# A change to a kernel

A Trainium2 kernel in raw Bass. Each change is traced through the code before it is run; then its result is given, and at the end why.

## The inputs

From the reference program:

~~~python
kernel_name = 'mk_decoder_preln_d1_seqx_r4_23ee3c'
~~~

The reference program's inputs, by name, type and shape:

~~~text
x: float32 [4, 512, 512]
ctx_512: float32 [4, 512, 128]
L0_attn_weight_qkv: float32 [3072, 512]
L0_attn_weight_proj: float32 [512, 2048]
L0_ffn_gate_w: float32 [8, 512]
L0_ffn_w1: float32 [8, 352, 512]
L0_ffn_w2: float32 [8, 352, 512]
L0_ffn_w3: float32 [8, 512, 352]
L0_ffn_sw1: float32 [704, 512]
L0_ffn_sw2: float32 [704, 512]
L0_ffn_sw3: float32 [512, 704]
~~~

## The kernel

This version passes the check below. Parts that the changes do not touch are left out, as marked.

~~~python
from collections import namedtuple
from contextlib import ExitStack
import concourse.bass as bass
from concourse import mybir
P = 128
ALU = mybir.AluOpType
ACT = mybir.ActivationFunctionType
AX_X = mybir.AxisListType.X
F32 = mybir.dt.float32
F32R = mybir.dt.float32r
BF16 = mybir.dt.bfloat16
BATCH, SEQ, HID = 4, 512, 512
TOK_TILES = SEQ // P
TILES = BATCH * TOK_TILES
KC = HID // P
GROUPS, QPG, D = 4, 4, 128
NPROJ = QPG + 2
EPS = 1e-5
MASKED = -3.0e38
ATT_SCALE = float(D) ** -0.5
PROJ_ORDER = [QPG, QPG + 1, 0, 1, 2, 3]
UNITS = QPG * TOK_TILES
class Count:
    def __init__(self, sem, start=0):
        self.sem, self.start, self.n = sem, start, 0
    def mark(self, ins):
        ins.then_inc(self.sem, 1)
        self.n += 1
        return self.start + self.n
# ... lines 30 to 45 stand in the diff
        plan = side_work(b, first, last)
        for s in range(UNITS + (3 if b == BATCH - 1 and last else 0)):
            start = [op for op, at in START_CROSS if at == (b, s)] if last else []
            ops += start[0:1]
# ... lines 50 to 68 stand in the diff
    return op[0] == "turn" or (op[0] == "chain" and op[1] == "vt")
FIRST, MIDDLE, LAST = (True, False), (False, False), (False, True)
STEPS = {place: attention_steps(*place) for place in (FIRST, MIDDLE, LAST)}
N_CHAIN = sum(map(is_chain, STEPS[MIDDLE]))
N_TURN = sum(map(is_turn, STEPS[MIDDLE]))
N_UNIT, N_HEAD, N_QKV, N_SPLIT = BATCH * UNITS, BATCH * QPG, BATCH * NPROJ, NPROJ + QPG
assert N_CHAIN % 2 == 0 and N_TURN % 2 == 0 and N_HEAD % 2 == 0
def walk(place):
    c, t, k = (TOK_TILES, 1, 0) if place == FIRST else (0, 0, 0)
    for op in STEPS[place]:
        yield op, c, t, k
        c += is_chain(op)
# ... lines 81 to 93 stand in the diff
    p = PROJ_ORDER[piece]
    return slice(p * P, (p + 1) * P)
def unit_of(u):
    return u // UNITS % BATCH, u // TOK_TILES % QPG, u % TOK_TILES
def products(pe, dst, pairs):
    for n, (lhs, rhs) in enumerate(pairs):
        last = pe.matmul(dst, lhs, rhs, start=(n == 0), stop=(n == len(pairs) - 1))
    return last
def turned(pe, dst, src, ident):
    return pe.matmul(dst, src, ident, start=True, stop=True, is_transpose=True)
def moments(eng, count, src, st, first, n, s_var):
    for t in range(n):
        tile_moments(eng, count, src, st, first, t)
    gather_moments(eng, count, st, first, n, s_var)
def tile_moments(eng, count, src, st, first, t):
    count.mark(eng.bn_stats(st["stats"][:, first + t, :], src[:, t, :]))
def gather_moments(eng, count, st, first, n, s_var):
    tiles = slice(first, first + n)
    eng.wait_ge(count.sem, count.start + count.n)
    count.mark(eng.memset(st["nt"][:, tiles], 0.0))
    for t in range(first, first + n):
        ready = count.mark(eng.bn_aggr(st["mv"][:, t, :], st["stats"][:, t, :]))
# ... lines 116 to 127 left out
KV, XG, XD = 8, 4, 16
# ... lines 129 to 134 left out
def cross_steps(kv, m_left):
    turns = {0: ("k", 0, 2), 1: ("q", 0, 2), 2: ("m", 1, 0), 4: ("o", 0, -2), 6: ("m", 0, 1), 7: ("q", 1, 2)}
    ops = []
    s_units = iter(range(XG * TOK_TILES))
    for k in range(8):
        units = [("s", next(s_units)) for _ in range(2)] if m_left >= 1 else []
        ops += units[0:1]
        if m_left >= 0:
            ops += [("st", 2 * k + 1), ("st", 2 * k)]
        ops += units[1:]
        if k in turns and (m_left >= turns[k][2] if turns[k][0] != "o" else kv >= 2):
            ops.append(("t",) + turns[k])
        if kv >= 1 and m_left >= -1 and k % 2:
            ops.append(("pv", k // 2))
        ops.append(("end", k))
    return ops
# ... lines 151 to 155 left out
SINCE = [next(d for d in range(1, 17) if BANKS[n - d] == BANKS[n]) for n in range(16)]
# ... lines 157 to 168 left out
TOP = 2
# ... lines 170 to 182 left out
RING = 3
# ... lines 184 to 186 left out
COLUMN = {s: n for n, s in enumerate(BIG_AT + SMALL_AT)}
Step = namedtuple("Step", "x load y opens closes")
def ffn_steps():
# ... lines 190 to 193 left out
    for s in range(N_SLOT):
        for _ in range(2 if COLUMN[s] < N_BIG else 1):
            steps.append(Step(x, 2 + s, x, True, True))
# ... lines 197 to 203 left out
LOAD_FIRST = [min(i for i, s in enumerate(FFN) if s.load == n) for n in range(N_LOAD)]
LOAD_LAST = [max(i for i, s in enumerate(FFN) if s.load == n) for n in range(N_LOAD)]
X_FIRST = [min(i for i, s in enumerate(FFN) if s.x == n) for n in range(N_Y)]
X_LAST = [max(i for i, s in enumerate(FFN) if s.x == n) for n in range(N_Y)]
# ... lines 208 to 222 left out
TURNS = [("g", 0), ("x", 0)] + [("g", t) for t in range(1, EARLY_LOGITS)]
# ... lines 224 to 230 left out
def mixed_before(i):
    plan = {4: 4, 5: 8, 6: 13, 7: 18, 8: 23, 9: 28}
    return plan.get(i - TAIL_AT, 0) if i < N_FFN else TOP * TILES
def over_items(item):
    def batch(b, before, left):
        for kv in range(KV):
            item(b, kv, cross_steps(before + kv, left - kv))
    def run(eng):
# ... lines 239 to 242 left out
        for kv in range(2):
            item(BATCH, kv, cross_steps(KV, -1 - kv))
    return run
def build(nc, x, ctx_in, w_qkv_t, w_proj_t, gate_t, w1_t, w2_t, w3_t, kinds, out):
# ... lines 247 to 254 left out
    with ExitStack() as whole:
# ... lines 256 to 259 left out
        ps = whole.enter_context(nc.psum_tensor("ps", [P, 8, 512], F32))
# ... lines 261 to 277 left out
        s_wp = [sem(f"s_wp{n}") for n in range(NPROJ)]
        s_wo = sem("s_wo")
        s_wh = sem("s_wh")
        s_wl = sem("s_wl")
# ... lines 282 to 286 left out
        s_te = sem("s_te")
# ... lines 288 to 290 left out
        s_g = sem("s_g")
        s_q = sem("s_q")
        s_ql = sem("s_ql")
        s_tl = sem("s_tl")
        s_res = sem("s_res")
        S_BANK, T_BANK, O_BANK, G_BANK = 0, 2, 4, 6
# ... lines 297 to 360 left out
        wh = sba("wh", [P, KC, NPROJ * P], F32R)
        woh = sba("woh", [P, QPG, HID], F32R)
        with ExitStack() as come:
            w_raw = come.enter_context(nc.sbuf_tensor("w_raw", [P, KC, NPROJ * P], F32))
            wo_raw = come.enter_context(nc.sbuf_tensor("wo_raw", [P, QPG, HID], F32))
        wl = sba("wl", [P, KC, NPROJ * P], F32R)
        wol = sba("wol", [P, QPG, HID], F32R)
        qh = sba("qh", [P, QPG, SEQ], F32R)
        ql = sba("ql", [P, QPG, SEQ], F32R)
# ... lines 370 to 374 left out
        pth = sba("pth", [P, 4 * TOK_TILES - 3, P], F32R)
        ptl = sba("ptl", [P, 4 * TOK_TILES - 3, P], F32R)
        probs_all = sba("probs", [P, TOK_TILES * (TOK_TILES + 1) // 2 * P])
        probs = [probs_all[:, i * (i + 1) // 2 * P:(i + 1) * (i + 2) // 2 * P] for i in range(TOK_TILES)]
        ah = sba("ah", [P, QPG, SEQ], F32R)
        with ExitStack() as come:
            staged = come.enter_context(nc.sbuf_tensor("staged", [P, QPG, SEQ], F32))
        al = sba("al", [P, QPG, SEQ], F32R)
# ... lines 383 to 397 left out
        q3 = sbb("q3", [P, 2, 2, SEQ], F32R)
# ... lines 399 to 438 left out
        place = sbc("place", [P, TOP, TILES], mybir.dt.int32)
# ... lines 440 to 458 left out
        before_t = sbc("before_t", [P, P], BF16)
        ones_b = sbc("ones_b", [P, P], BF16)
        gate_s = sbc("gate_s", [P, KC, EXPERTS])
        weights_1 = block_of_weights(1)
        weights = [block_of_weights(0), weights_1, weights_2]
        w12_raw, w3_raw, w12h, w12l, w3h, w3l = ([w[k] for w in weights] for k in range(6))
        pc.close()
        gate_ps = ps[:, LOGIT, 0:EXPERTS * TILES].rearrange("p (t e) -> p t e", t=TILES)
        rank_ps = ps[:, RANK, 0:EXPERTS * (TILES + 1)]
        rows_x = nc.dram_tensor("rows_x", (SORTED, HID), F32).ap()
        rows_y = nc.dram_tensor("rows_y", (SORTED, HID), F32).ap()
        block = whole.enter_context(nc.Block())
        @block.sync
        def _(sp):
            for b in range(BATCH):
                sp.dma_start(res[:, b * TOK_TILES:(b + 1) * TOK_TILES, :], x_v[b]).then_inc(s_x[b], 16)
                if b == 0:
                    for n in range(NPROJ):
                        sp.dma_start(w_raw[:, :, columns(n)], w_v[0][:, :, columns(n)]).then_inc(s_wp[n], 16)
            sp.dma_start(wo_raw[:, :, :], wo_v[0]).then_inc(s_wo, 16)
            for g in range(GROUPS - 1):
                for n in range(NPROJ):
                    sp.wait_ge(s_g, chains_done(g, last_use(n)))
                    sp.dma_start(w_raw[:, :, columns(n)], w_v[g + 1][:, :, columns(n)]).then_inc(s_wp[n], 16)
                sp.wait_ge(s_g, chains_done(g + 1, TOK_TILES - 1))
                sp.dma_start(wo_raw[:, :, :], wo_v[g + 1]).then_inc(s_wo, 16)
            sp.wait_ge(s_q, N_QKV * GROUPS)
            sp.dma_start(ctx_s[:, :, :], ctx_v[0]).then_inc(s_ctx, 16)
            with sp.Fori(0, BATCH - 1) as b:
                sp.wait_ge(s_kc, 2 * TOK_TILES * b + 2 * TOK_TILES)
                sp.dma_start(ctx_s[:, :, :], ctx_v[b + 1]).then_inc(s_ctx, 16)
            def load_piece(which, load):
                buf = load % RING
                if 2 <= load < 2 + N_SLOT:
                    col = COLUMN[load - 2]
                    block = sp.value_load(slot_i[0:1, col:col + 1], min_val=0, max_val=EXPERTS - 1)
                else:
                    block = EXPERTS + (load if load < 2 else load - 2 - N_SLOT)
                if load >= RING:
                    last = LOAD_LAST[load - RING]
                    if which < 2:
                        sp.wait_ge((s_h1, s_h2)[which], last + 1)
                    else:
                        sp.wait_ge(s_y, last + 1)
                if which < 2:
                    sp.dma_start(w12_raw[buf][:, :, which, :], (w1_v, w2_v)[which][:, :, bass.ds(block * WIDE, WIDE)])\
                        .then_inc(s_wd[which][buf], 16)
                else:
                    sp.dma_start(w3_raw[buf][:, :, :], w3_t[bass.ds(block * WIDE, WC * P), :]
                                 .rearrange("(i p) n -> p i n", p=P)).then_inc(s_wd[which][buf], 16)
# ... lines 509 to 512 left out
            def take_rows(q):
                if q >= 4:
                    sp.wait_ge(s_ft, HEAD_TILES + q - 4 + 1)
                sp.dma_start(mixed[:, q % 4, :], rows_x[row_of(q):row_of(q) + P, :]).then_inc(s_xr[q % 4], 16)
            def keep_rows(q):
                sp.wait_ge(s_ya, q + 1)
                sp.dma_start(rows_y[row_of(q):row_of(q) + P, :], y_s[:, q % Y_RING, :]).then_inc(s_ys[q % Y_RING], 16)
            sp.wait_ge(s_zero, 1)
            sp.dma_start(rows_x.rearrange("(n p) c -> p n c", p=P),
                         w3_raw[0][:, 0:1, :].to_broadcast([P, SORTED // P, HID])).then_inc(s_blank, 16)
            for which in range(2):
                load_piece(which, 0)
            sp.wait_ge(s_blank, 16)
            load_piece(2, 0)
            sp.wait_ge(s_to, ITEMS)
            sp.dma_start(gate_s[:, :, :], gate_v).then_inc(s_gw, 16)
            for which in range(3):
                load_piece(which, 1)
            sp.wait_ge(s_tab, 1)
            sp.wait_ge(s_sort, 16 * TOP * TILES)
            for q in range(2):
                take_rows(q)
            sp.wait_ge(s_ft, HEAD_TILES)
            for which in range(3):
                load_piece(which, 2)
# ... lines 538 to 553 left out
            for b in range(2):
                sp.wait_ge(s_mix, TOP * TOK_TILES * (b + 1))
                sp.dma_start(out_v[b], res[:, b * TOK_TILES:(b + 1) * TOK_TILES, :]).then_inc(s_out, 16)
            for t in range(2 * TOK_TILES, TILES, 2):
                sp.wait_ge(s_yd, t + 2)
                sp.wait_ge(s_mix, TOP * (t + 2))
                sp.dma_start(out_v[t // TOK_TILES][:, t % TOK_TILES:t % TOK_TILES + 2, :], res[:, t:t + 2, :])\
                    .then_inc(s_out, 16)
            sp.wait_ge(s_out, 16 * (2 + TOK_TILES))
        @block.gpsimd
        def _(pool):
# ... lines 565 to 582 left out
            pool.wait_ge(s_q, N_QKV * GROUPS)
# ... lines 584 to 594 left out
            def build_keys(b, part):
# ... lines 596 to 605 left out
                for i in range(TOK_TILES):
                    pool.tensor_tensor(kc[:, i, kvs, :, XD:2 * XD].bitcast(F32R), both[i], kc[:, i, kvs, :, 0:XD],
                                       ALU.subtract).then_inc(s_kc, 1)
            def build_queries(slot, kv, value):
# ... lines 610 to 615 left out
                for i in range(TOK_TILES):
                    pool.tensor_tensor(xq[:, slot, i, :, 2 * XD:3 * XD].bitcast(F32R), src[:, i],
                                       xq[:, slot, i, :, 0:XD], ALU.subtract).then_inc(s_xq, 1)
# ... lines 619 to 621 left out
            def put_maxima(slot, pair, units, value):
# ... lines 623 to 626 left out
                pool.tensor_tensor(xq[:, slot, :, heads, X_ONE + 1].bitcast(F32R), xmax[:, slot % 2, :, heads],
                                   xq[:, slot, :, heads, X_ONE], ALU.subtract).then_inc(s_mq, 1)
# ... lines 629 to 644 left out
            def cross(b, first, last):
                for kv in range(KV):
                    m = KV * b + kv
                    if not (last and kv >= KV - 3):
# ... lines 649 to 653 left out
                    if kv == 3 and not last:
                        power_next(b)
                    if not (last and kv >= KV - 2):
# ... lines 657 to 661 left out
                    if last and 4 <= kv < 7:
                        power(kv - 4, 2 * BATCH + kv - 3)
                    if not (last and kv == KV - 1):
# ... lines 665 to 667 left out
                    if kv in (3, KV - 2) and not last:
# ... lines 669 to 671 left out
                    if not (last and kv == KV - 1):
# ... lines 673 to 710 left out
            for t in range(TILES):
                for r in range(TOP):
                    pool.indirect_dma_start(rows_x, bass.IndirectOffsetOnAxis(ap=place[:, r, t:t + 1], axis=0),
# ... lines 714 to 716 left out
            for n in range(TOP * TILES):
# ... lines 718 to 720 left out
                pool.indirect_dma_start(mixed[:, n % 8, :], None, rows_y,
                                        bass.IndirectOffsetOnAxis(ap=place[:, r, t:t + 1], axis=0))\
                    .then_inc(s_back[n % 8], 16)
        @block.tensor
        def _(pe):
            pe.wait_ge(s_cst, 8)
            def turn_tile(t):
# ... lines 728 to 730 left out
                for c in range(KC):
                    last = turned(pe, ps[:, S_BANK + t % 4, c * P:(c + 1) * P],
                                  staged[:, t % 4, c * P:(c + 1) * P], ident[:, :])
                last.then_inc(s_xt, 1)
            for t in range(TOK_TILES):
                turn_tile(t)
            def project(piece, b, bank):
                toks = slice(b * SEQ, (b + 1) * SEQ)
                products(pe, ps[:, G_BANK + bank, :],
                         [(w[:, c, columns(piece)], xx[:, c, toks])
                          for w, xx in ((wh, xh), (wl, xh), (wh, xl)) for c in range(KC)]).then_inc(s_g, 1)
            def turn_v(bank):
                for t in range(TOK_TILES):
                    last = turned(pe, ps[:, T_BANK + bank, t * P:(t + 1) * P], v_t[:, t * P:(t + 1) * P], ident[:, :])
                last.then_inc(s_t, 1)
            def scores(u):
                b, h, i = unit_of(u)
                w = (i + 1) * P
                pe.matmul(ps[:, S_BANK + u % 2, i * P:w], ident_b[:, :], mask[:, :], start=True, stop=True)
                for q, kk in ((qh, kh), (qh, kl), (ql, kh)):
                    ins = pe.matmul(ps[:, S_BANK + u % 2, 0:w], q[:, h, i * P:w], kk[:, b % 2, 0:w],
                                    start=False, stop=True, skip_group_check=True)
                ins.then_inc(s_s, 1)
            pe.wait_ge(s_xl, TOK_TILES)
            for n, behind in PROLOGUE:
                pe.wait_ge(s_wl, n + 1)
# ... lines 757 to 770 stand in the diff
                if not before:
                    pe.wait_ge(s_ql, lows_of(g, 0))
                elif before[0][0][0] == "out":
# ... lines 774 to 780 stand in the diff
                if kind == "k":
                    pe.wait_ge(s_kc, TOK_TILES)
                elif kind == "q":
                    pe.wait_ge(s_xq, TOK_TILES * (item + 1))
                else:
                    pe.wait_ge(s_mq, 1)
                if n:
                    pe.wait_ge(s_ta, n)
                for i in range(TOK_TILES):
                    src = kc[:, i, item].rearrange("p s c -> p (s c)") if kind == "k" else \
                        xq[:, item, i, 2 * which:2 * which + 2, :].rearrange("p h c -> p (h c)")
                    ins = turned(pe, ps[:, XT, i * P:(i + 1) * P], src, ident[:, :])
                ins.then_inc({"k": s_kt, "q": s_qt, "m": s_mt}[kind], 1)
            def group(g, place):
                for op, c, t, k in walk(place):
                    if op[0] == "first_t":
                        n = FIRST_TURNS.index(op[1:])
                        if n == 0:
                            pe.wait_ge(s_res, TILES * g + (BATCH - 1) * TOK_TILES + 1)
                        turn_first(op[1], op[2], op[3], n)
                    elif op[0] == "first_s":
                        h, i = score_of(op[1])
                        if op[1] == 0:
                            pe.wait_ge(s_ta, len(FIRST_TURNS))
                        if op[1] >= 2:
                            pe.wait_ge(s_xmax, op[1] - 1)
                        pe.matmul(ps[:, G_BANK + op[1] % 2, :], q3[half_of(h), 0, h // 2, i * P:(i + 1) * P],
                                  k3[half_of(h), 0, :], start=True, stop=True).then_inc(s_xs, 1)
# ... lines 809 to 815 stand in the diff
                        pe.wait_ge(s_pn, N_UNIT * g + op[1] + 1)
                        pe.wait_ge(s_tl, turns_done(g, t) - 1)
                        for j in range(op[1] % TOK_TILES + 1):
                            ins = turned(pe, ps[:, T_BANK + (1 + t) % 2, j * P:(j + 1) * P],
                                               probs[op[1] % 4][:, j * P:(j + 1) * P], ident[:, :])
                        ins.then_inc(s_t, 1)
                    elif op[0] == "pv":
                        b, h = op[1] // QPG, op[1] % QPG
                        pe.wait_ge(s_tl, turns_done(g, t))
                        for j in reversed(range(TOK_TILES)):
                            for v, p in ((vh, pth), (vl, pth), (vh, ptl)):
                                ins = pe.matmul(ps[:, O_BANK + h % 2, j * P:], v[:, b % 2, j, :],
                                                p[:, 4 * j:3 * j + TOK_TILES, :].rearrange("p i n -> p (i n)"),
                                                start=(j == TOK_TILES - 1 and (v, p) == (vh, pth)), stop=True,
                                                skip_group_check=True)
                        ins.then_inc(s_pv, 1)
                    elif op[0] == "out":
                        i, b = op[1:]
                        if i == 0:
                            pe.wait_ge(s_al, N_HEAD * g + QPG * (b + 1))
                            pe.wait_ge(s_wl, N_SPLIT * g + (N_SPLIT if b >= 0 else 0))
                            if place == LAST and b == BATCH - 1:
                                pe.wait_ge(s_xmax, XG * TOK_TILES)
                        chain_taken(g, place, c)
                        toks = slice(i * P, (i + 1) * P)
                        products(pe, ps[:, G_BANK + c % 2, :],
                                 [(a[:, h, toks], w[:, h, :])
                                  for a, w in ((ah, woh), (ah, wol), (al, woh)) for h in range(QPG)]).then_inc(s_g, 1)
# ... lines 844 to 854 stand in the diff
            with pe.Fori(1, GROUPS - 1) as g:
                group(g, MIDDLE)
            group(GROUPS - 1, LAST)
            pe.wait_ge(s_res, GROUPS * TILES + 1)
            def cross(b, kv, steps):
                m = KV * b + kv
                now, ahead2 = ("st", 0) in steps, ("t", "k", 0, 2) in steps
                taken = TA_START + TA_ITEM * m
                if isinstance(m, int) and m == ITEMS - 1:
                    taken -= 3
                start = taken
                before_is_result = not now
                for op in steps:
                    if op[0] == "t":
                        kind, which, off = op[1:]
                        if before_is_result:
                            pe.wait_ge(s_od, m - 1 if kind != "o" else m - 2)
                        else:
                            pe.wait_ge(s_ta, taken)
                        before_is_result = kind == "o"
                        taken = taken + (kind != "o")
                        slot = (kv + off) % 4
                        if kind == "k":
# ... lines 878 to 883 left out
                        elif kind in "qm":
                            if kind == "q":
                                pe.wait_ge(s_xq, TOK_TILES * m + 3 * TOK_TILES)
                            else:
                                pe.wait_ge(s_mq, 2 * (m + off) + which + 1)
                            for i in range(TOK_TILES):
                                src = xq[:, slot, i, 2 * which:2 * which + 2, :].rearrange("p h c -> p (h c)")
                                ins = turned(pe, ps[:, XT, i * P:(i + 1) * P], src, ident[:, :])
                            ins.then_inc(s_qt if kind == "q" else s_mt, 1)
# ... lines 893 to 898 left out
                    elif op[0] == "s":
# ... lines 900 to 905 left out
                        pe.matmul(ps[:, XS + BANKS[op[1]], :], q3[half_of(h), (kv + 1) % 2, h // 2, i * P:(i + 1) * P],
# ... lines 907 to 917 left out
                    elif op[0] == "pv":
                        j, before = op[1], (kv - 1) % KV
# ... lines 920 to 924 left out
                        for h in range(XG):
                            ins = pe.matmul(ps[VW * h:VW * (h + 1), XO, :], vx[:, before % 4, j, :],
# ... lines 927 to 930 left out
            turn_first("m", 0, 0, len(FIRST_TURNS))
            turn_first("q", 1, 1, len(FIRST_TURNS) + 1)
            over_items(cross)(pe)
            pe.wait_ge(s_to, ITEMS)
            def bank_of_turn(kind, n):
                at = TURNS.index((kind, n))
                if at >= 2:
                    before, m = TURNS[at - 2]
                    pe.wait_ge(s_gh if before == "g" else s_fl, m + 1)
# ... lines 940 to 1001 left out
            def results(i):
# ... lines 1003 to 1011 left out
                for a, w in ((hh, w3h), (hh, w3l), (hl, w3h)):
                    for k in range(WC):
                        rows = P if k + 1 < WC else ROWS_LAST
                        pairs.append((a[0:rows, i % 2, k, :], w[buf][0:rows, k, :]))
                for m, (lhs, rhs) in enumerate(pairs):
# ... lines 1017 to 1043 left out
        def _(act):
            act.nop().then_inc(s_exp, 1)
            act.nop().then_inc(s_te, 1)
# ... lines 1047 to 1052 left out
            def split_in(n, value):
                act.wait_ge(s_wp[n], value)
                act.copy(wh[:, :, columns(n)], w_raw[:, :, columns(n)]).then_inc(s_wh, 1)
            def take(piece, b, bank):
                name = PROJ_ORDER[piece]
                src = ps[:, G_BANK + bank, :]
                if piece == 0:
                    ins = act.copy(kh[:, b % 2, :], src)
                elif piece == 1:
# ... lines 1062 to 1065 left out
            def exponentials(g, u):
                w = (u % TOK_TILES + 1) * P
                act.wait_ge(s_max, N_UNIT * g + u + 1)
                act.activation(probs[u % 4][:, 0:w], ps[:, S_BANK + u % 2, 0:w], ACT.Exp,
                               bias=nmax[:, u % 4:u % 4 + 1], accum_out=rsum[:, u % 4:u % 4 + 1]).then_inc(s_exp, 1)
            for n in range(NPROJ):
                split_in(n, 16)
            for n, behind in PROLOGUE:
                act.wait_ge(s_g, n + 1)
                take(n, 0, n % 2).then_inc(s_q, 1)
# ... lines 1076 to 1078 left out
            act.copy(vh[:, 0, :, :], ps[:, T_BANK + 1, :].rearrange("p (j d) -> p j d", j=TOK_TILES)).then_inc(s_te, 1)
            exponentials(0, 0)
            def take_turned(kind, which, slot, value):
                act.wait_ge({"k": s_kt, "q": s_qt, "m": s_mt}[kind], value)
                dst = {"k": k3[:, slot, :], "q": q3[:, slot % 2, which, :], "m": q3m[:, which, :]}[kind]
                act.copy(dst, ps[:, XT, :]).then_inc(s_ta, 1)
            def group(g, place):
                for op, c, t, k in walk(place):
                    if op[0] == "first_t":
                        take_turned(op[1], op[2], op[3], op[3] + 1 if op[1] == "k" else 2 * op[3] + op[2] + 1)
                    elif op[0] == "score":
                        exponentials(g, op[1])
                    elif op[0] == "split_out":
# ... lines 1092 to 1094 left out
                    elif op[0] == "split_in":
                        split_in(op[1], 16 * g + 32)
                    elif op[0] == "turn":
                        i = op[1] % TOK_TILES
                        act.wait_ge(s_t, turns_done(g, t))
                        act.copy(pth[:, i:4 * i + 1:3, :],
                                 ps[:, T_BANK + (1 + t) % 2, 0:(i + 1) * P].rearrange("p (j n) -> p j n", n=P))\
                           .then_inc(s_te, 1)
                    elif op[0] == "pv":
                        act.wait_ge(s_pv, N_HEAD * g + op[1] + 1)
                        act.copy(ah[:, op[1] % QPG, :], ps[:, O_BANK + op[1] % 2, :]).then_inc(s_ah, 1)
                    elif op[0] == "chain" and is_chain(op):
                        act.wait_ge(s_g, chains_done(g, c))
                        take(piece_of(op[1]), op[2], c % 2).then_inc(s_q, 1)
                    elif op[0] == "chain":
                        act.wait_ge(s_t, turns_done(g, t))
                        act.copy(vh[:, op[2] % 2, :, :],
                                 ps[:, T_BANK + (1 + t) % 2, :].rearrange("p (j d) -> p j d", j=TOK_TILES))\
                           .then_inc(s_te, 1)
            group(0, FIRST)
            with act.Fori(1, GROUPS - 1) as g:
                group(g, MIDDLE)
            group(GROUPS - 1, LAST)
            take_turned("m", 0, 0, 1)
            take_turned("q", 1, 1, 4)
            def cross(b, kv, steps):
                m = KV * b + kv
                for op in steps:
# ... lines 1123 to 1127 left out
                    elif op[0] == "t" and op[1] != "o":
                        kind, which, off = op[1:]
                        take_turned(kind, which, (kv + off) % 4, m + off + 1 if kind == "k" else 2 * (m + off) + which + 1)
                    elif op == ("pv", TOK_TILES - 1):
# ... lines 1132 to 1146 left out
            def high_w(which, load):
                buf = load % RING
                act.wait_ge(s_wd[which][buf], 16 * (load // RING) + 16)
                if which < 2:
                    act.copy(w12h[buf][:, :, which, :], w12_raw[buf][:, :, which, :])\
                        .then_inc((s_a1, s_a2)[which], 1)
# ... lines 1153 to 1200 left out
        def _(dve):
            dve.nop().then_inc(s_res, 1)
            dve.nop().then_inc(s_tl, 1)
            count = Count(s_dve)
            def low(t):
                dve.wait_ge(s_xh, t + 1)
                cols = slice(t * P, (t + 1) * P)
                dve.tensor_tensor(xl[:, :, cols], ps[:, S_BANK + t % 4, :].rearrange("p (c n) -> p c n", c=KC),
                                  xh[:, :, cols].bitcast(F32), ALU.subtract).then_inc(s_xl, 1)
# ... lines 1210 to 1213 left out
                roots(dve, count, norm, b * TOK_TILES, TOK_TILES, s_pow, b + 1)
            def normal(dst, t):
                return dve.tensor_scalar(dst, res[:, t, :], mv[:, t, 0:1], rstd[:, t:t + 1], ALU.subtract, ALU.mult)
            def turnable(t):
                if t >= 4:
                    dve.wait_ge(s_xt, t - 3)
                normal(staged[:, t % 4, :], t).then_inc(s_xn, 1)
            def low_chain(piece, b, bank, value):
                dve.wait_ge(s_q, value)
                src = ps[:, G_BANK + bank, :]
                if piece == 0:
                    ins = dve.tensor_tensor(kl[:, b % 2, :], src, kh[:, b % 2, :].bitcast(F32), ALU.subtract)
                else:
                    h = PROJ_ORDER[piece]
                    ins = dve.scalar_tensor_tensor(ql[:, h, :], src, ATT_SCALE, qh[:, h, :].bitcast(F32), ALU.mult,
                                                   ALU.subtract)
                ins.then_inc(s_ql, 1)
            def low_values(b, bank, value):
                dve.wait_ge(s_te, value)
                dve.tensor_tensor(vl[:, b % 2, :, :], ps[:, T_BANK + bank, :].rearrange("p (j d) -> p j d", j=TOK_TILES),
                                  vh[:, b % 2, :, :].bitcast(F32), ALU.subtract).then_inc(s_tl, 1)
# ... lines 1235 to 1242 stand in the diff
                    low_chain(3, 0, 1, 4)
            def split(dst, hi, raw, value):
                dve.wait_ge(s_wh, value)
                dve.tensor_tensor(dst, raw, hi.bitcast(F32), ALU.subtract).then_inc(s_wl, 1)
            def split_in(n, value):
                split(wl[:, :, columns(n)], wh[:, :, columns(n)], w_raw[:, :, columns(n)], value)
            moments_of(0)
            roots_of(0)
            lows(0)
            for n in range(NPROJ):
                split_in(n, n + 1)
            low_chain(0, 0, 0, 1)
            moments_of(1)
            for b in range(1, BATCH):
                roots_of(b)
                if b < BATCH - 1:
                    moments_of(b + 1)
                lows(b)
            low_values(0, 1, 2)
            def maxima(g, u):
                w = (u % TOK_TILES + 1) * P
                dve.wait_ge(s_s, N_UNIT * g + u + 1)
                dve.tensor_reduce(nmax[:, u % 4:u % 4 + 1], ps[:, S_BANK + u % 2, 0:w], AX_X, ALU.max,
                                  negate=True).then_inc(s_max, 1)
            def weigh(g, u, count):
                i, w = u % 4, (u % TOK_TILES + 1) * P
                dve.wait_ge(s_exp, N_UNIT * g + u + 2)
                count.seal(dve, dve.reciprocal(rinv[:, i:i + 1], rsum[:, i:i + 1]))
                dve.tensor_scalar(probs[i][:, 0:w], probs[i][:, 0:w], rinv[:, i:i + 1], None, ALU.mult)\
                   .then_inc(s_pn, 1)
            maxima(0, 0)
            res_b = res[:, :, :].rearrange("p (b t) c -> p b t c", b=BATCH)
            def query(b, t):
                dve.tensor_scalar(xn[:, t, :], res_b[:, b, t, :], mv[:, t, 0:1], rstd[:, t:t + 1],
                                  ALU.subtract, ALU.mult).then_inc(s_xn2, 1)
            def queries(b):
                for t in range(TOK_TILES):
                    query(b, t)
            def maximum(m, slot, u, bank):
                h, i = score_of(u)
# ... lines 1283 to 1291 stand in the diff
                        moments(dve, count, res_b[:, 0], norm, 0, TOK_TILES, s_var)
                    elif op[0] == "roots":
                        roots(dve, count, norm, 0, TOK_TILES, s_pow, BATCH + 1)
                    elif op[0] == "queries":
                        dve.wait_ge(s_q, N_QKV * GROUPS)
                        queries(0)
                    elif op[0] == "first_s":
                        maximum(0, 0, op[1], G_BANK + op[1] % 2)
                    if op[0] == "score":
                        maxima(g, op[1])
# ... lines 1302 to 1318 stand in the diff
                    elif op[0] == "split_in":
                        split_in(op[1], N_SPLIT * g + N_SPLIT + op[1] + 1)
                    elif op[0] == "pv":
                        dve.wait_ge(s_ah, N_HEAD * g + op[1] + 1)
                        dve.tensor_tensor(al[:, op[1] % QPG, :], ps[:, O_BANK + op[1] % 2, :],
                                          ah[:, op[1] % QPG, :].bitcast(F32), ALU.subtract).then_inc(s_al, 1)
                    elif op[0] == "out":
                        tile = op[2] % BATCH * TOK_TILES + op[1]
# ... lines 1327 to 1332 stand in the diff
            assert used == N_UNIT
            with dve.Fori(1, GROUPS - 1) as g:
                used = group(g, MIDDLE, N_UNIT * g + base)
            assert used == N_UNIT
            used = group(GROUPS - 1, LAST, N_UNIT * (GROUPS - 1) + base)
            count = Count(s_dve, N_UNIT * (GROUPS - 1) + base + used)
            counts = [count]
            def cross(b, kv, steps):
                m = KV * b + kv
                if kv == 0 and not (isinstance(b, int) and b in (0, BATCH)):
                    counts.append(Count(s_dve, counts[0].start + counts[0].n + X_MARKS * b - X_MARKS))
                count = counts[-1]
                final = isinstance(b, int) and b == BATCH - 1
                pending = None
                def norm_piece(k):
                    if isinstance(b, int) and b == BATCH:
                        return
                    if final:
                        if 2 <= kv < 5 and k % 2:
                            if k == 1:
                                dve.wait_ge(s_to, KV * (kv - 1))
                            tile_moments(dve, count, res_b[:, kv - 2], norm, (kv - 2) * TOK_TILES, k // 2)
# ... lines 1355 to 1396 left out
            def low_x(n):
                dve.wait_ge(s_fh, n + 1)
                dve.tensor_tensor(x_l[:, n % 2], ps[:, TURN + TURNS.index(("x", n)) % 2, :].rearrange("p (c n) -> p c n", c=KC),
                                  x_h[:, n % 2].bitcast(F32), ALU.subtract).then_inc(s_fl, 1)
            def low_w(which, load):
                buf = load % RING
                dve.wait_ge((s_a1, s_a2, s_a3)[which], load + 1)
                if which < 2:
                    lo, hi, raw = w12l[buf][:, :, which, :], w12h[buf][:, :, which, :], w12_raw[buf][:, :, which, :]
                else:
                    lo, hi, raw = w3l[buf][:, :, :], w3h[buf][:, :, :], w3_raw[buf][:, :, :]
                dve.tensor_tensor(lo, raw, hi.bitcast(F32), ALU.subtract).then_inc((s_b1, s_b2, s_b3)[which], 1)
# ... lines 1409 to 1412 left out
            def low_hidden(i):
                dve.wait_ge(s_hh, i + 1)
                dve.tensor_tensor(hl[:, i % 2].rearrange("p k n -> p (k n)"), ps[:, HT, 0:WC * P],
                                  hh[:, i % 2].rearrange("p k n -> p (k n)").bitcast(F32), ALU.subtract).then_inc(s_hl, 1)
# ... lines 1417 to 1435 left out
            def softmax_and_picks():
                dve.wait_ge(s_lg, TILES)
                count.seal(dve, dve.tensor_reduce(gmax[:, :], gate_ps, AX_X, ALU.max))
                dve.tensor_tensor(logit[:, :, :], gate_ps, spread(gmax[:, :]), ALU.subtract).then_inc(s_lb, 1)
# ... lines 1440 to 1454 left out
            def places():
# ... lines 1456 to 1462 left out
                count.seal(dve, dve.tensor_tensor(counts_e[:, 0, :], counts_e[:, 0, :], counts_e[:, 1, :], ALU.subtract))
# ... lines 1464 to 1466 left out
                count.seal(dve, dve.tensor_tensor(begins[:, :, :], ends[:, :, :], counts_e[:, :, :], ALU.subtract))
# ... lines 1468 to 1481 left out
                dve.tensor_copy(place[:, :, :], place_f[:, :, :]).then_inc(s_place, 1)
            def slots():
# ... lines 1484 to 1495 left out
                count.seal(dve, dve.scalar_tensor_tensor(small, small, float(EXPERTS), free_f[:, :], ALU.subtract, ALU.mult))
# ... lines 1497 to 1502 left out
            for which in range(2):
                low_w(which, 0)
# ... lines 1505 to 1539 left out
def kernel(x, ctx_512, L0_attn_weight_qkv, L0_attn_weight_proj, L0_ffn_gate_w, L0_ffn_w1, L0_ffn_w2, L0_ffn_w3,
# ... lines 1541 to 1568 left out
    args = [nc.dram_tensor(f"in_{n}", a.shape, mybir.dt.from_np(a.dtype), kind="ExternalInput").ap()
            for n, a in arrays.items()]
    out = nc.dram_tensor("out", (BATCH, SEQ, HID), F32, kind="ExternalOutput").ap()
# ... lines 1572 to 1574 left out
~~~

## The check

Each version is built for the chip and then run in the instruction-level simulator with its race detector on. The run must end, and the outputs must be finite and agree with the reference within bounds. A version can fail by a data race, a semaphore race, a deadlock, NaN or inf, wrong values, a read of memory that it has not written, or a refusal by the build. The simulator fills memory that was never written with NaN and refuses most reads of bytes that still belong to an earlier tile.

## Change 1, to the kernel above

~~~diff
--- before.py
+++ after.py
@@ -30,16 +30,16 @@
     def seal(self, eng, ins):
         eng.wait_ge(self.sem, self.mark(ins))
 def side_work(b, first, last):
-    plan = {6: ["k"], 7: ["v"], 8: ["q0"], 10: ["q1"], 11: ["vt"], 12: ["q2"], 14: ["q3"]}
+    plan = {1: ["q3"], 7: ["k"], 9: ["v"], 11: ["q0"], 12: ["vt"], 13: ["q1"], 15: ["q2"]}
     if b == BATCH - 1 and last:
-        plan = {18: ["y0", "y1", "y2", "y3"]}
+        plan = {1: ["q3"], 18: ["y0", "y1", "y2", "y3"]}
     if b > 0 or not first:
-        plan[2], plan[3], plan[4] = ["y0"], ["y1"], ["y2", "y3"]
+        plan[3], plan[4], plan[5] = ["y0"], ["y1", "y2"], ["y3"]
     return plan
 FIRST_TURNS = [("k", 0, 0), ("q", 0, 0), ("q", 1, 0), ("k", 0, 1), ("q", 0, 1)]
 START_CROSS = ([(("moments",), (2, 6)), (("roots",), (2, 8)), (("queries",), (3, 2))]
-               + [(("first_t", kind, which, item), (3, 5 + n // 2)) for n, (kind, which, item) in enumerate(FIRST_TURNS)]
-               + [(("first_s", u), (3, 9 + u // 2)) for u in range(16)])
+               + [(("first_t", kind, which, item), (3, 8 + n // 2)) for n, (kind, which, item) in enumerate(FIRST_TURNS)]
+               + [(("first_s", u), (3, 10 + u // 2)) for u in range(16)])
 def attention_steps(first, last):
     ops = []
     for b in range(BATCH):
@@ -50,19 +50,20 @@
             score, done = b * UNITS + s + 1, b * UNITS + s - 1
             if s < UNITS and score < BATCH * UNITS + (not last):
                 ops.append(("score", score))
-            if b == 0 and UNITS // 2 <= s < UNITS // 2 + QPG:
-                ops.append(("split_out", s - UNITS // 2))
-            if b == BATCH - 1 and s < NPROJ and not last:
-                ops.append(("split_in", s))
-            ops += [("chain", c, (b + 1) % BATCH) for c in plan.get(s, []) if c[0] != "y"]
+            if b == 0 and 10 <= s < 10 + QPG:
+                ops.append(("split_out", s - 10))
+            if b == BATCH - 1 and 2 <= s < 2 + NPROJ and not last:
+                ops.append(("split_in", s - 2))
+            ops += [("chain", c, b if c == "q3" else (b + 1) % BATCH) for c in plan.get(s, []) if c[0] != "y"]
+            ops += [("out", int(c[1]), b if s > UNITS else b - 1) for c in plan.get(s, []) if c[0] == "y"]
             if s <= UNITS + 1 and done % TOK_TILES == 0 and (done >= TOK_TILES or not first):
                 ops.append(("pv", done // TOK_TILES - 1))
             if s <= UNITS and (done >= 0 or not first):
                 ops.append(("turn", done))
-            ops += [("out", int(c[1]), b if s > UNITS else b - 1) for c in plan.get(s, []) if c[0] == "y"]
             ops += start[1:]
     return ops
-PROLOGUE = [(0, ()), (1, ()), (2, range(4, 8)), (3, ()), (4, range(8, 12)), (5, range(12, 16))]
+PROLOGUE = [(0, ()), (1, ()), (2, range(4, 8)), (3, ()), (4, range(8, 16))]
+N_PRE = len(PROLOGUE)
 def is_chain(op):
     return op[0] == "out" or (op[0] == "chain" and op[1] != "vt")
 def is_turn(op):
@@ -81,13 +82,16 @@
         t += is_turn(op)
         k += is_chain(op) and op[0] == "chain"
 def chains_done(g, c):
-    return NPROJ - TOK_TILES + N_CHAIN * g + c + 1
+    return N_PRE - TOK_TILES + N_CHAIN * g + c + 1
 def turns_done(g, t):
     return N_TURN * g + t + 1
 def lows_of(g, k):
-    return (NPROJ - 1) * (1 + BATCH * g + k // NPROJ) + k % NPROJ - (k % NPROJ > 1)
+    return N_PRE - 1 + (NPROJ - 1) * (BATCH * g + k // NPROJ) + k % NPROJ - (k % NPROJ > 2)
+def head_ready(g, b, h):
+    return lows_of(g, NPROJ * b + 1 if h == QPG - 1 else NPROJ * (b - 1) + 4 + h)
 def last_use(piece):
-    return [c for op, c, t, k in walk(MIDDLE) if op[0] == "chain" and op[2] == BATCH - 1 and is_chain(op)][piece]
+    return next(c for op, c, t, k in walk(MIDDLE) if op[0] == "chain" and op[2] == BATCH - 1 and is_chain(op)
+                and piece_of(op[1]) == piece)
 def piece_of(name):
     return {"k": 0, "v": 1}[name] if name in "kv" else 2 + int(name[1:])
 def columns(piece):
@@ -757,14 +761,14 @@
                 if n == 3:
                     pe.wait_ge(s_q, 2)
                 elif n >= 2:
-                    pe.wait_ge(s_ql, lows_of(0, n - 1 - NPROJ))
+                    pe.wait_ge(s_ql, n // 2)
                 project(n, 0, n % 2)
                 for t in behind:
                     turn_tile(t)
             pe.wait_ge(s_xl, TILES)
             pe.wait_ge(s_q, 2)
             turn_v(1)
-            pe.wait_ge(s_ql, lows_of(0, 3 - NPROJ))
+            pe.wait_ge(s_ql, head_ready(0, 0, 0))
             scores(0)
             def chain_taken(g, place, c):
                 before = [(op, k) for op, n, t, k in walk(place) if is_chain(op) and n == c - 2]
@@ -774,7 +778,7 @@
                     i, b = before[0][0][1:]
                     pe.wait_ge(s_res, TILES * g + b * TOK_TILES + i + 2)
                 elif before[0][0][1] == "v":
-                    pe.wait_ge(s_q, N_QKV * g + NPROJ + before[0][1] + 1)
+                    pe.wait_ge(s_q, N_QKV * g + N_PRE + before[0][1] + 1)
                 else:
                     pe.wait_ge(s_ql, lows_of(g, before[0][1] + 1))
             def turn_first(kind, which, item, n):
@@ -809,7 +813,7 @@
                     elif op[0] == "score":
                         u = op[1]
                         if u % TOK_TILES == 0:
-                            pe.wait_ge(s_ql, lows_of(g, NPROJ * (u // UNITS - 1) + 3 + unit_of(u)[1]))
+                            pe.wait_ge(s_ql, head_ready(g, u // UNITS, unit_of(u)[1]))
                         pe.wait_ge(s_exp, N_UNIT * g + u)
                         scores(u)
                     elif op[0] == "turn":
@@ -844,11 +848,11 @@
                     elif is_chain(op):
                         n = piece_of(op[1])
                         if op[2] == 0:
-                            pe.wait_ge(s_wl, N_SPLIT * g + N_SPLIT + n + 1)
+                            pe.wait_ge(s_wl, N_SPLIT * g + (NPROJ if op[1] == "q3" else N_SPLIT + n + 1))
                         chain_taken(g, place, c)
                         project(n, op[2], c % 2)
                     elif op[0] == "chain":
-                        pe.wait_ge(s_q, NPROJ + N_QKV * g + k - 1)
+                        pe.wait_ge(s_q, N_PRE + N_QKV * g + k - 1)
                         pe.wait_ge(s_tl, turns_done(g, t) - 1)
                         turn_v((1 + t) % 2)
             group(0, FIRST)
@@ -1235,8 +1239,8 @@
             def lows(b):
                 for t in range(b * TOK_TILES, (b + 1) * TOK_TILES):
                     turnable(t)
-                if b:
-                    low_chain(b + 1 + (b > 1), 0, (b + 1 + (b > 1)) % 2, b + 2 + (b > 1))
+                if b in (1, 2):
+                    low_chain(2 * b, 0, 0, 2 * b + 1)
                 for t in range(b * TOK_TILES, (b + 1) * TOK_TILES):
                     low(t)
                 if b == 1:
@@ -1283,9 +1287,27 @@
                 dve.wait_ge(s_xs, 16 * m + u + 1)
                 dve.tensor_reduce(xmax[:, slot, i, h:h + 1], ps[:, bank, :], AX_X, ALU.max,
                                   negate=True).then_inc(s_xmax, 1)
+            def low_turned(g, op, t):
+                if op[0] == "turn":
+                    i = op[1] % TOK_TILES
+                    dve.wait_ge(s_te, turns_done(g, t) + 1)
+                    dve.tensor_tensor(ptl[:, i:4 * i + 1:3, :],
+                                      ps[:, T_BANK + (1 + t) % 2, 0:(i + 1) * P].rearrange("p (j n) -> p j n", n=P),
+                                      pth[:, i:4 * i + 1:3, :].bitcast(F32), ALU.subtract).then_inc(s_tl, 1)
+                else:
+                    low_values(op[2], (1 + t) % 2, turns_done(g, t) + 1)
+            def last_turns(place):
+                turns = []
+                for op, c, t, k in walk(place):
+                    if op[0] == "score":
+                        turns = []
+                    if is_turn(op):
+                        turns.append((op, t))
+                return turns
             def group(g, place, base):
                 count = Count(s_dve, base)
                 weighed = 0
+                lag = [] if place == FIRST else [(op, t - N_TURN) for op, t in last_turns(MIDDLE)]
                 for op, c, t, k in walk(place):
                     if op[0] == "moments":
                         dve.wait_ge(s_res, TILES * g + TOK_TILES + 1)
@@ -1302,17 +1324,17 @@
                     if op[0] == "score" or (op[0] == "turn" and op[1] >= weighed):
                         weigh(g, weighed, count)
                         weighed += 1
+                    if op[0] == "score" and lag:
+                        for turn in lag:
+                            low_turned(g, *turn)
+                        lag = []
                     if op[0] == "turn":
-                        i = op[1] % TOK_TILES
-                        dve.wait_ge(s_te, turns_done(g, t) + 1)
-                        dve.tensor_tensor(ptl[:, i:4 * i + 1:3, :],
-                                          ps[:, T_BANK + (1 + t) % 2, 0:(i + 1) * P].rearrange("p (j n) -> p j n", n=P),
-                                          pth[:, i:4 * i + 1:3, :].bitcast(F32), ALU.subtract).then_inc(s_tl, 1)
+                        lag.append((op, t))
                     elif op[0] == "chain" and is_chain(op):
                         if op[1] != "v":
-                            low_chain(piece_of(op[1]), op[2], c % 2, N_QKV * g + NPROJ + k + 1)
+                            low_chain(piece_of(op[1]), op[2], c % 2, N_QKV * g + N_PRE + k + 1)
                     elif op[0] == "chain":
-                        low_values(op[2], (1 + t) % 2, turns_done(g, t) + 1)
+                        lag.append((op, t))
                     elif op[0] == "split_out":
                         split(wol[:, op[1], :], woh[:, op[1], :], wo_raw[:, op[1], :],
                               N_SPLIT * g + NPROJ + op[1] + 1)
@@ -1327,6 +1349,9 @@
                         dve.wait_ge(s_g, chains_done(g, c))
                         dve.tensor_tensor(res[:, tile, :], ps[:, G_BANK + c % 2, :], res[:, tile, :], ALU.add)\
                            .then_inc(s_res, 1)
+                if place == LAST:
+                    for turn in lag:
+                        low_turned(g, *turn)
                 return count.n
             base = count.n
             used = group(0, FIRST, base)
~~~

### Trace

1. Diff in order.
   - `side_work`: q3 moves to step 1 of its own batch. The outs (y) are at 3, 4, 5, and k, v, q0, vt, q1, q2 at 7, 9, 11, 12, 13, 15.
   - `START_CROSS`: first turns start at step 8 and first scores at step 10.
   - `attention_steps`: splits shift, and "out" moves ahead of "pv" and "turn".
   - `PROLOGUE` drops to 5 chains (`N_PRE`).
   - Formulas changed: `chains_done`, `lows_of`, `head_ready`, `last_use`.
   - PE waits on s_ql, s_q and s_wl change.
   - DVE prologue: lows come from `b in (1, 2)`.
   - DVE group: low halves of turns (ptl, vl, s_tl) are put in `lag` and issued at the next "score", or after the loop in LAST.

2. Chain counts. MIDDLE has 10 chains per batch, so N_CHAIN = 40. FIRST starts at c=4 and has 36. `chains_done(0, 4)` = 5-4+5 = 6, the first chain after 5 prologue chains. FIRST ends at c=39 with 41, and group 1 c=0 gives 42. The s_q total is 5 + 24·3 + 19 = 96 = N_QKV·GROUPS. This agrees with the sync engine's wait.

3. Is bank 6 reused too early, since prologue n=4 and q3 at c=4 both use bank 0 of G? `chain_taken` finds no op at c=2 and waits s_ql >= `lows_of(0, 0)` = 4. Prologue lows are pieces 0, 2, 3, 4 (four increments), so piece 4 has been read. Closed. Within the prologue, n=2 waits for 1 (piece 0 low) and n=4 waits for 2 (piece 2 low). n=3 waits s_q 2, since v is read by ACT only.

4. `head_ready`. (0,0,0) gives `lows_of(0,-2)` = 4-5+4-1 = 2, which is k and head 0. Head 1 gives 3, head 2 gives 4, and head 3 gives `lows_of(0,1)` = 5. Batch 1 head 0 gives `lows_of(0,4)` = 7 (q3 5, k 6, q0 7). These match the DVE order. For `qh`, q0 of the next batch is at step 11 after local score 12, and q1 is at 13. q2 is at 15, and q3 is at step 1 after the previous head-3 score at step 14. Each ACT take waits s_g behind those matmuls, and the Trainium skill's TensorE page says MATMULs complete in program order. No overwrite occurs.

5. Weights. q3 of batch 3 runs at step 1, and its `split_in` is at step 7. The sync engine reloads piece 5 only after `chains_done(g, last_use(5))`, so wh holds. The `wo_raw` reload waits `chains_done(g + 1, 3)`, which now covers y2 and not y3. Can woh be overwritten under y3? ACT writes woh at steps 10 to 13. Its take of k at step 7 has waited for a later chain than y3, so the write is ordered. q3 at b=0 waits s_wl 10g+6, which equals six split_in results.

6. `ah`/`al`. y3 at step 5 now precedes pv of head 0 on PE, and ACT writes `ah[:, 0]` only after s_pv. The reorder keeps out's operands intact. vt at step 12 has k = 6b+4, so it waits s_q for N_PRE+24g+6b+3, exactly through v.

7. Lag, middle trip. At step s DVE meets "score", runs `maxima`, `weigh`, then flushes the turn of step s-1. PE at step s issues scores first, then pv or turn. The turn waits `s_tl, turns_done(g, t) - 1` = 68g+t. The low of turn j leaves s_tl at 68g+j+2, so the wait needs the low of turn t-2. With one turn per step that was flushed at the score of step s-1. At step 12 vt and turn need the lows of the turns from steps 10 and 11, both flushed by the score of step 12. pv needs the low of turn t-1, flushed at this step's score, which PE has already fed. This runs.

8. Lag across groups. `last_turns(MIDDLE)` ends with the turn of step 15 only, since score 64 is emitted when not last. Its t is 67, and t-68 = -1. Then `turns_done(g,-1)+1` = 68g+1 is the right s_te value, and the bank (1-1)%2 = 0 matches (1+67)%2 = 0.

9. Lag at the end of LAST: is there a score to flush at each of steps 15, 16, 17 of b=3? The condition is `score < BATCH * UNITS + (not last)`.
   - Step 14: score = 48+14+1 = 63 < 64, emitted. DVE flushes turn 60 (step 13), then appends turn 61.
   - Step 15: score = 64, not < 64, absent. Turn 62 is appended.
   - Step 16: `s < UNITS` is false. Turn 63 is appended.

   The only other flush is `if place == LAST:` after the whole loop.

10. PE in those steps. Turn 62 needs the low of turn 60, which is present. Turn 63 at step 16 has t-2 = turn 61, because batch 3 of LAST has no vt. PE therefore waits for an s_tl increment that sits in DVE's `lag`.

    Can DVE reach the end of its loop without PE? At step 16 it takes first_s 12, issued by PE at the start of that step. Then comes turn 63 with `weigh(63)`, which needs only exp(63), already served. Then first_s 13 comes from `ops += start[1:]` after the turn. `maximum` waits `s_xs >= 16*m + u + 1` = 14, but PE issues first_s 13 after turn 63, where it is blocked.

    Even without that, step 17 "pv" makes DVE wait s_ah for pv 15. PE's pv 15 itself waits s_tl for turn 63's low. Nothing else increments s_tl in the printed code.

11. START_CROSS ordering. first_t 4 and first_s 0, 1 share step 10. The turn comes first, and first_s 0 waits s_ta 5. The G banks are free because first_t 0 waits s_res 16g+13. The value of XT is left out.

12. Weighing. Steps 2 to 8 close on counted waits. The remaining fault is a cycle: PE turn 63 waits for DVE low 61, which comes after DVE first_s 13, which waits for PE first_s 13, behind PE turn 63. It depends on no timing and holds on every schedule. No race or stale read was found ahead of it. The forecast is a hang in the last group's tail.

Verdict before the run: it deadlocks (chance of passing: 3 in 100).

### Result

The version failed with a data race.

~~~text
RaceCondition: Single-core race (core 0)
WRITE(wo_raw) without proper synchronization with prior op READ(wol) which is PE instruction #1275, but this WRITE is only synchronized with PE instructions through #1262. The current op is SDMA packets on HWDGE queue of SP (qSPDynamicHW) engines 0,1,2,3,4,5,6,7,8,9,10,11,12,13,14,15 (#17 on engine 0).
Prior Instruction I-4393 :  PE Matmult out=[dt.float32@ps_set+3072:[[4096, 128], [1, 512]]] in=[dt.float32r@wol_set:[[2048, 128], [1, 512]], dt.float32r@ah_set+384:[[2048, 128], [1, 128]]] start_tensor_calc=False stop_tensor_calc=False tile_size=(128, 128) tile_position=(0, 0) 
Current Instruction I-76 :  SP DMACopy wait:S[s_g]>=45 out=[dt.float32@wo_raw_set:[[2048, 128], [512, 4], [1, 512]]] in=[dt.float32@in_w_proj_t_set+262144:[[512, 128], [65536, 4], [1, 512]]] queue=qSPDynamicHW mode=Copy oob_is_err=True cce_op=AluOpType.bypass single_packet=False ant_dge_precooked=True  update:S[s_wo]+=16
~~~

## Trying a fix

The SP DMA waits for `s_g` >= 45 before refilling `wo_raw`; PE #1275, an output product, still reads `wol`, and 45 covers PE only through #1262. `wol` follows the closed stack of `wo_raw`, likely in its bytes. `chains_done(1, 3)` is 5-4+40+3+1 = 45. Moving q3 to step 1 makes it c=0 and y0 to y3 c=1 to 4, so 45 ends at y2. Step 5 cleared only `woh`. The reload must wait for y3, `chains_done(g + 1, TOK_TILES)` = 46; `last_use` already follows the weight pieces. Behind it stands the cycle of steps 9, 10 and 12: after score 63 nothing flushes `lag` before PE needs the low of turn 61. Flushing at turns 62 and 63 supplies it and keeps the lag elsewhere.

~~~diff
--- before.py
+++ after.py
@@ -485,5 +485,5 @@
                     sp.wait_ge(s_g, chains_done(g, last_use(n)))
                     sp.dma_start(w_raw[:, :, columns(n)], w_v[g + 1][:, :, columns(n)]).then_inc(s_wp[n], 16)
-                sp.wait_ge(s_g, chains_done(g + 1, TOK_TILES - 1))
+                sp.wait_ge(s_g, chains_done(g + 1, TOK_TILES))
                 sp.dma_start(wo_raw[:, :, :], wo_v[g + 1]).then_inc(s_wo, 16)
             sp.wait_ge(s_q, N_QKV * GROUPS)
@@ -1331,4 +1331,8 @@
                     if op[0] == "turn":
                         lag.append((op, t))
+                        if place == LAST and op[1] >= N_UNIT - 2:
+                            for turn in lag:
+                                low_turned(g, *turn)
+                            lag = []
                     elif op[0] == "chain" and is_chain(op):
                         if op[1] != "v":
@@ -1350,7 +1354,4 @@
                         dve.tensor_tensor(res[:, tile, :], ps[:, G_BANK + c % 2, :], res[:, tile, :], ALU.add)\
                            .then_inc(s_res, 1)
-                if place == LAST:
-                    for turn in lag:
-                        low_turned(g, *turn)
                 return count.n
             base = count.n
~~~

Count 46 comes after y3, and the refill is next needed at step 10, so the later wait closes no cycle. At step 15 DVE issues lows 61 and 62, at step 16 low 63; PE turn 62 needs only low 60, turn 63 then finds 61, and pv 15 finds 63. The order of `s_tl` increments is unchanged. The risk left is a reuse in the last group resting on left-out allocations, such as the bank XT. Chance of passing: 86 in 100.

The patched version passed the check.

The run confirms both changes together: the refill of `wo_raw` behind 46, and the lows of the last turns issued before PE needs them. Neither hunk ran alone, so the cycle of steps 9, 10 and 12 is proven only by recount, and the patched version was not run on a chip. The patch cures the race. It gives up the change's lag at turns 62 and 63 of the last group. The refill's overlap with y3 was the race itself.

## Why change 1 failed

A DMA may overwrite a buffer only after the earlier reads and writes of every tensor that shares its bytes. The message shows that `wo_raw` and `wol` share bytes, and the printed allocations fit it: `wl` and `wol` follow the closed `come` block in the same shapes and order as `w_raw` and `wo_raw`. Before the change y3 was c = 3, so the SP wait ended exactly at it.

The second rule is for the cycle: an engine must issue the low that PE waits for before it waits for anything that PE issues behind that wait.

A chip could be harmed: the Trainium skill's architecture page calls unsynchronised access to the same memory a real hazard. y3 could multiply raw weights in place of low parts.

The trace in hindsight. Step 5 went wrong. It counted the wait correctly ("covers y2 and not y3") but asked only "Can woh be overwritten under y3?". It followed ACT's later write of `woh` and closed there. It never asked what the DMA itself overwrites, though `for a, w in ((ah, woh), (ah, wol), (al, woh))` shows `wol` as an operand of y3.

Step 12's "Steps 2 to 8 close on counted waits" and "No race or stale read was found ahead of it" rest on that gap. Its cycle was therefore not the only remaining fault.

The hang of steps 9, 10 and 12 recounts correctly. It lies in the last group, after the reported race, so no run shows it. The patched version does not have it: its flush also fires on turns with `op[1] >= N_UNIT - 2`, so low 61 is issued at turn 62.

To carry over. When a change inserts or moves a chain in a counted sequence, recompute every wait that names a chain by position. For a DMA behind such a wait, check the readers and writers of every tensor allocated over its destination's bytes.
